# A change to a kernel

A Trainium2 kernel in Tile. Each change is traced through the code before it is run; then its result is given, and at the end why.

## The inputs

The reference program's inputs, by name, type and shape:

~~~text
x: float32 [64, 32, 256]
ctx_1024: float32 [64, 257, 256]
L0_xattn_Wq: float32 [256, 256]
L0_xattn_bq: float32 [256]
L0_xattn_Wk: float32 [256, 256]
L0_xattn_bk: float32 [256]
L0_xattn_Wv: float32 [256, 256]
L0_xattn_bv: float32 [256]
L0_xattn_Wo: float32 [256, 256]
L0_xattn_bo: float32 [256]
L0_attn_Wqkv: float32 [256, 768]
L0_attn_bqkv: float32 [768]
L0_attn_Wout: float32 [256, 256]
L0_attn_bout: float32 [256]
L0_attn_Wgate: float32 [256, 256]
L0_attn_bgate: float32 [256]
L0_attn_pos_bias: float32 [40, 16]
L0_ffn_w_gate: float32 [768, 256]
L0_ffn_w_up: float32 [768, 256]
L0_ffn_w_down: float32 [256, 768]
L1_xattn_Wq: float32 [256, 256]
L1_xattn_bq: float32 [256]
L1_xattn_Wk: float32 [256, 256]
L1_xattn_bk: float32 [256]
L1_xattn_Wv: float32 [256, 256]
L1_xattn_bv: float32 [256]
L1_xattn_Wo: float32 [256, 256]
L1_xattn_bo: float32 [256]
L1_attn_Wqkv: float32 [256, 768]
L1_attn_bqkv: float32 [768]
L1_attn_W1p: float32 [256, 64]
L1_attn_W2p: float32 [256, 64]
L1_attn_plucker_scale: float32 [16]
L1_attn_Wout: float32 [256, 256]
L1_attn_bout: float32 [256]
L1_ffn_w1_w: float32 [1024, 256]
L1_ffn_w1_s: float32 [1024]
L1_ffn_w2_w: float32 [1024, 256]
L1_ffn_w2_s: float32 [1024]
L1_ffn_h1_w: float32 [1024, 1024]
L1_ffn_h1_s: float32 [1024]
L1_ffn_h2_w: float32 [1024, 1024]
L1_ffn_h2_s: float32 [1024]
L1_ffn_w3_w: float32 [256, 1024]
L1_ffn_w3_s: float32 [256]
~~~

## The kernel

This version passes the check below. Parts that the changes do not touch are left out, as marked.

~~~python
from contextlib import ExitStack
from itertools import cycle
import numpy as np
import concourse.bass as bass
import concourse.tile as tile
from concourse import bass_isa, mybir
from concourse._compat import with_exitstack
from concourse.masks import make_identity
F32 = mybir.dt.float32
F32R = mybir.dt.float32r
I32 = mybir.dt.int32
I16 = mybir.dt.int16
AF = mybir.ActivationFunctionType
ALU = mybir.AluOpType
AX = mybir.AxisListType
PSUM = bass.MemoryType.PSUM
B, L, D, S = 64, 32, 256, 257
H, HD = 16, 16
NT = B * L
P = 128
NTILE = NT // P
NST = NTILE // 4
ST = 4 * P
SK = S - 1
F0 = 768
F1 = 1024
NEG = -1.0e30
MAGIC = 12582912.0
QMAX = 32767.0
EPS = 1e-5
_COLS = {}
# ... lines 32 to 39 left out
NCOL = _n
_ROWS = {n: i for i, n in enumerate(
    ("x0_bv", "x0_bo", "a0_bv", "a0_bo", "x1_bv", "x1_bo", "a1_bv", "a1_bo", "w3_s"))}
NROW = len(_ROWS)
F1_W = (("f1_w1", 2, F1), ("f1_w2", 2, F1), ("f1_h1", 8, F1), ("f1_h2", 8, F1), ("f1_w3", 8, D))
M_H8, M_H16, M_CAUSAL, M_BATCH, M_J = 0, 8, 24, 56, 60
NMASK = M_J + 96
def bc(ap, axis, n):
    a = ap.unsqueeze(axis)
    shape = list(a.shape)
    shape[axis] = n
    return a.to_broadcast(shape)
@with_exitstack
def tile_perceiver(ctx: ExitStack, tc: tile.TileContext, d: dict, out: bass.AP):
    nc = tc.nc
    const = ctx.enter_context(tc.tile_pool(name="const", bufs=1))
    small = ctx.enter_context(tc.tile_pool(name="small", bufs=3))
    ps = {}
    def psum_plan(stack, **bufs):
        ps.clear()
        for tag, n in bufs.items():
            ps[tag] = stack.enter_context(
                tc.tile_pool(name=f"ps_{tag}", bufs=n, space=PSUM, reuse_waits="tile")
            )
    def bank(tag):
        tag = tag if tag in ps else "mm"
        return ps[tag].tile([P, 512], F32, tag=tag, name=tag)
    hand_order = {nc.tensor.engine, nc.vector.engine, nc.scalar.engine, nc.gpsimd.engine}
    def mm_bank(i):
        return bank("mm") if i % 2 == 0 or "sc" not in ps else bank("sc")
    x = const.tile([P, NTILE, D], F32, tag="x", name="x")
    x_view = d["x"].rearrange("(t p) e -> p t e", p=P)
    def load_x(n):
        nc.sync.dma_start(x[:, 2 * n : 2 * n + 2, :], x_view[:, 2 * n : 2 * n + 2, :])
    load_x(0)
    cols = const.tile([P, NCOL], F32, tag="cols", name="cols")
    nc.scalar.dma_start(cols, d["cols"])
    masks = const.tile([P, NMASK], F32, tag="masks", name="masks")
    nc.scalar.dma_start(masks, d["masks"])
    upto_f1 = ExitStack()
    rowp = upto_f1.enter_context(tc.tile_pool(name="rowp", bufs=1))
    rows = rowp.tile([P, NROW, D], F32, tag="rows", name="rows")
    def load_rows(queue, a, b):
        queue.dma_start(
            rows[:, a:b].rearrange("p r e -> p (r e)"), d["rows"][a * D : b * D].partition_broadcast(P)
        )
    load_rows(nc.scalar, 0, 2)
    ident = const.tile([P, P], F32, tag="ident", name="ident")
    make_identity(nc, ident)
    eps = const.tile([P, 1], F32, tag="eps", name="eps")
    nc.gpsimd.memset(eps, EPS)
    mhalf = const.tile([P, 1], F32, tag="mhalf", name="mhalf")
    nc.gpsimd.memset(mhalf, -0.5)
    magic = const.tile([P, 1], F32, tag="magic", name="magic")
    nc.gpsimd.memset(magic, MAGIC)
    def col(name, i=0):
        a = _COLS[name][0] + i
        return cols[:, a : a + 1]
    def row(name):
        return rows[:, _ROWS[name], :]
    h8 = masks[:, M_H8 : M_H8 + 8]
# ... lines 101 to 105 left out
    h4 = const.tile([P, 4], F32, tag="h4", name="h4")
    nc.vector.tensor_tensor(h4, h8[:, 0:4], h8[:, 4:8], ALU.add)
    bias_of_head = {}
    for _b in ("x0_bk", "a0_bk", "a1_bk"):
        bh = const.tile([P, 2, 4], F32, tag=f"bh_{_b}", name=f"bh_{_b}")
# ... lines 111 to 113 left out
    x1_bvT = const.tile([P, 2], F32, tag="x1_bvT", name="x1_bvT")
    half_bg = const.tile([P, 2], F32, tag="half_bg", name="half_bg")
    a = _COLS["a0_bg"][0]
    nc.vector.tensor_scalar(half_bg, cols[:, a : a + 2], 0.5, None, ALU.mult)
    def load_w(pool, name, n, kt=2):
        w = pool.tile([P, kt, n], F32, tag=name, name=name)
        nc.sync.dma_start(w, d[name].rearrange("(k p) n -> p k n", p=P))
        return w
    def ln_stats(t0, n, tag):
        st6 = small.tile([P, n, 6], F32, tag=f"st6{tag}", name="st6", bufs=1)
        mv = small.tile([P, n, 2], F32, tag=f"mv{tag}", name="mv", bufs=2)
        for i in range(n):
            nc.vector.bn_stats(st6[:, i, :], x[:, t0 + i, :])
            nc.vector.bn_aggr(mv[:, i, :], st6[:, i, :])
        rstd = small.tile([P, n], F32, tag=f"rstd{tag}", name="rstd", bufs=2)
        nc.gpsimd.tensor_tensor(rstd, mv[:, :, 1], eps.to_broadcast([P, n]), ALU.add)
        nc.gpsimd.tensor_tensor(rstd, rstd, mhalf.to_broadcast([P, n]), ALU.pow)
        return mv, rstd
    def ln_transposed(pool, t0, stats, i0, dst):
        mv, rstd = stats
        xns = []
        for i in range(4):
            xn = pool.tile([P, D], F32, tag="xn", name="xn", bufs=3)
# ... lines 137 to 148 left out
    def proj_T(w, c0, src, i):
        pm = mm_bank(i)
        for k in range(2):
            nc.tensor.matmul(
                pm, lhsT=w[:, k, c0 : c0 + P], rhs=src[:, k, :], start=(k == 0), stop=(k == 1)
            )
        return pm
    def proj_qk(pool, w, c0, src, bias, tag):
        o = pool.tile([P, 2, ST], F32, tag=tag, name=tag, bufs=2)
        for m in range(2):
            pm = proj_T(w, c0 + m * P, src, m)
            nc.scalar.activation(o[:, m, :], pm, AF.Identity, bias=col(bias, m))
        return o
    def row2(pool, name):
        r2 = pool.tile([P, 2, D], F32, tag=f"r_{name}", name="row2", bufs=1)
        nc.gpsimd.tensor_copy(r2, bc(row(name), 1, 2))
        return r2
    def proj_v(w, c0, src, r2, vz):
        pm = bank("mm")
        for i in range(2):
# ... lines 169 to 181 left out
    def pair_scores(qT, kb, extra=None, mask=None):
        if "sc2" in ps:
            sc = ps["sc2"].tile([P, 2, 512], F32, tag="sc2", name="sc2")
        else:
            sc = ps["s4"].tile([P, 4, 512], F32, tag="s4", name="s4")[:, 0:2]
# ... lines 187 to 222 left out
    def pair_masked(pool, sc, mask, bufs=2):
        sm = pool.tile([P, 32, L], F32, tag="sm", name="sm", bufs=bufs)
        nc.vector.tensor_tensor(
            sm, sc.rearrange("p r (x s) -> p (r x) s", s=L), mask, ALU.add
        )
        return sm
    def pair_max(sm):
        mx = small.tile([P, 32], F32, tag="mx", name="mx")
        nc.vector.tensor_reduce(mx, sm, AX.X, ALU.max)
        return mx
    def pair_less(sm, mx, out=None):
        out = sm if out is None else out
        nc.vector.tensor_tensor(out, sm, bc(mx, 2, L), ALU.subtract)
    def pair_rec(pe):
        sums = small.tile([P, 32], F32, tag="sums", name="sums")
        nc.vector.tensor_reduce(sums, pe, AX.X, ALU.add)
        rec = small.tile([P, 32], F32, tag="rec2", name="rec2")
        nc.vector.reciprocal(rec, sums)
        return rec
    def pair_times(pe, rec):
        nc.vector.tensor_tensor(pe, pe, bc(rec, 2, L), ALU.mult)
        return pe
    def pair_turn(pool, pe):
        pt = pool.tile([P, 32, L], F32, tag="pt", name="pt", bufs=1)
        nc.vector.transpose(
            pt.rearrange("p x l -> p (x l)"), pe.rearrange("p x l -> p (x l)")
        )
        return pt
    def by_column(on_dve, dst, src, scale):
        if on_dve:
            nc.vector.tensor_scalar(dst, src, scale, None, ALU.mult)
        else:
            nc.scalar.activation(dst, src, AF.Copy, scale=scale)
    def pair_sums(pool, pb, vz, gate=None, tag="o"):
# ... lines 257 to 270 left out
        oT = pool.tile([P, 2, 2, P], F32, tag="oT2", name="oT2", bufs=2)
# ... lines 272 to 281 left out
        py = bank(tag)
# ... lines 283 to 289 left out
        py = py.rearrange("p (i e) -> p i e", i=2)
# ... lines 291 to 294 left out
    def absmax(dst, src):
        nc.vector.tensor_reduce(dst, src, AX.X, ALU.max, apply_absolute_value=True)
    def normalized(pool, n, stats):
        mv, rstd = stats
        xns = []
        for i in range(2):
            xn = pool.tile([P, D], F32, tag="xn", name="xn", bufs=4)
            nc.vector.tensor_scalar(
                xn, x[:, 2 * n + i, :], mv[:, i, 0:1], rstd[:, i : i + 1],
                ALU.subtract, ALU.mult,
            )
            xns.append(xn)
        return xns
    def transposed(xns, dst, mx=None):
        pt = bank("mm")
        for k in range(2):
            for i in range(2):
                nc.tensor.transpose(
                    pt[:, k * 2 * P + i * P : k * 2 * P + (i + 1) * P],
                    xns[i][:, k * P : (k + 1) * P], ident,
                )
        nc.scalar.copy(dst, pt.rearrange("p (k n) -> p k n", k=2))
        if mx is not None:
            absmax(mx, pt)
    def norm_T(pool, n, dst, mx=None):
        transposed(normalized(pool, n, ln_stats(2 * n, 2, "pr")), dst, mx)
    def proj2(w, c0, src):
        pm = bank("mm")
        for m in range(2):
            for k in range(2):
                nc.tensor.matmul(
                    pm[:, m * 2 * P : (m + 1) * 2 * P],
                    lhsT=w[:, k, c0 + m * P : c0 + (m + 1) * P], rhs=src[:, k, :],
                    start=(k == 0), stop=(k == 1),
                )
        return pm.rearrange("p (m n) -> p m n", m=2)
    def queries2(pool, w, c0, src, bias):
        return queries_from(pool, proj2(w, c0, src), bias)
    def queries_from(pool, pm, bias):
        q = pool.tile([P, 2, 2 * P], F32, tag="qT", name="qT", bufs=2)
        for m in range(2):
            nc.scalar.activation(q[:, m, :], pm[:, m], AF.Identity, bias=col(bias, m))
        return q
    def add_row2(n, name):
        xs = x[:, 2 * n : 2 * n + 2, :]
        nc.gpsimd.tensor_tensor(xs, xs, bc(row(name), 1, 2), ALU.add)
    j_lines = const.tile([P, P], F32, tag="j_lines", name="j_lines")
    own_head = const.tile([P, 8], F32, tag="own_head", name="own_head")
    def lines_matrices(pool):
        last = pool.tile([96, 6], F32, tag="last6", name="last6")
        nc.vector.tensor_reduce(
            last, jmat.rearrange("p (h c) -> p c h", c=6), AX.X, ALU.add, apply_absolute_value=True
        )
        place = pool.tile([96, 6], F32, tag="place", name="place")
        for c in range(6):
            nc.vector.tensor_copy(place[:, c : c + 1], last[:, 5 - c : 6 - c])
        to = pool.tile([96, 2, 2, 4, 8], F32, tag="to", name="to")
        nc.gpsimd.memset(to, 0.0)
        hh = h16.rearrange("p (m r h) -> p m r h", m=2, r=2)
        for r in range(2):
            for m in range(2):
                nc.vector.tensor_tensor(
                    to[:, r, m, :, 0:6], bc(hh[:, m, r], 2, 6), bc(place, 1, 4), ALU.mult
                )
        to = to.rearrange("p r m h c -> p (r m h c)")
        among = pool.tile([96, 2, 4], F32, tag="among", name="among")
        nc.vector.tensor_tensor(among, hh[:, :, 0], hh[:, :, 1], ALU.add)
        js = pool.tile([96, 96], F32, tag="js", name="js")
        nc.vector.tensor_scalar(js, jmat, col("plk")[:96], None, ALU.mult)
        yield
        pm = bank("mm")
        nc.tensor.matmul(pm[:96, :P], lhsT=js, rhs=to, start=True, stop=True)
        nc.tensor.matmul(
            pm[:, P : P + 8], lhsT=to, rhs=among.rearrange("p m h -> p (m h)"),
            start=True, stop=True,
        )
        half = pool.tile([96, P], F32, tag="half", name="half")
        nc.vector.tensor_copy(half, pm[:96, :P])
        nc.vector.tensor_copy(own_head, pm[:, P : P + 8])
        yield
        pm = bank("mm")
        nc.tensor.matmul(pm[:, :P], lhsT=to, rhs=half, start=True, stop=True)
        nc.vector.tensor_copy(j_lines, pm[:, :P])
    def inverse_root(pool, y, v):
        shape = list(v.shape)
        bits = pool.tile(shape, I32, tag="ir_b", name="ir_b")
# ... lines 381 to 384 left out
        t = pool.tile(shape, F32, tag="ir_t", name="ir_t")
        h = pool.tile(shape, F32, tag="ir_h", name="ir_h")
        nc.vector.tensor_scalar(h, v, -0.5, None, ALU.mult)
        for i in range(3):
# ... lines 389 to 391 left out
            if i == 0:
                yield
    def value_tiles(pool, n):
        vzs = []
        for i in range(n):
            vz = pool.tile([P, 2, 8, 3, HD], F32, tag=f"vz{i}", name=f"vz{i}", bufs=1)
            nc.gpsimd.memset(vz, 0.0)
            vzs.append(vz)
        return cycle(vzs)
    NF = F0 // P
    upto_x1 = ExitStack()
    w_f0 = upto_x1.enter_context(tc.tile_pool(name="w_f0", bufs=1, side="right"))
    wupT = w_f0.tile([P, 2, F0], F32, tag="wupT", name="wupT")
    wgtT = w_f0.tile([P, 2, F0], F32, tag="wgtT", name="wgtT")
    wdnT = w_f0.tile([P, NF, D], F32, tag="wdnT", name="wdnT")
    f0_xT = w_f0.tile([P, NST, 2, ST], F32, tag="f0_xT", name="f0_xT")
    f0_mx = w_f0.tile([P, NTILE // 2], F32, tag="f0_mx", name="f0_mx")
    def dequantize(pool):
        for name, dst, no, ni in (
            ("f0_gt", wgtT, F0, D), ("f0_up", wupT, F0, D), ("f0_dn", wdnT, D, F0),
        ):
            a = no // P
            w = pool.tile([P, a, ni], F32, tag="w", name="w", bufs=1)
            nc.sync.dma_start(w, d[name].rearrange("(a p) i -> p a i", p=P))
            nb = a * ni // 32
            wb = w.rearrange("p a (n e) -> p (a n) e", e=32)
            yield
            s = pool.tile([P, nb], F32, tag="s", name="s", bufs=1)
            nc.vector.tensor_reduce(s, wb, AX.X, ALU.max, apply_absolute_value=True)
            nc.vector.tensor_scalar(s, s, 1.0 / 7.0, 1e-12, ALU.mult, ALU.max)
            rs = pool.tile([P, nb], F32, tag="rs", name="rs", bufs=1)
            nc.vector.reciprocal(rs, s)
            yield
            nc.vector.tensor_tensor(wb, wb, bc(rs, 2, 32), ALU.mult)
            nc.vector.tensor_scalar(w, w, MAGIC, MAGIC, ALU.add, ALU.subtract)
            yield
            nc.vector.tensor_tensor(wb, wb, bc(s, 2, 32), ALU.mult)
            flat = dst.rearrange("p k n -> p (k n)")
            blocks = [(k, j) for k in range(ni // P) for j in range(a)]
            for n0 in range(0, len(blocks), 4):
                yield
                pt = bank("mm")
                for n, (k, j) in enumerate(blocks[n0 : n0 + 4]):
                    nc.tensor.transpose(
                        pt[:, n * P : (n + 1) * P], w[:, j, k * P : (k + 1) * P], ident
                    )
                nc.scalar.copy(flat[:, n0 * P : (n0 + 4) * P], pt)
    def scale_of(mx, tag, pre=None):
        *_, sr = scale_steps(mx, tag, pre)
        return sr
    def scale_steps(mx, tag, pre=None):
        m1 = small.tile([P, 1], F32, tag="m1", name="m1")
        nc.vector.tensor_reduce(m1, mx, AX.X, ALU.max)
        m2 = small.tile([P, 1], F32, tag="m2", name="m2")
        nc.gpsimd.partition_all_reduce(m2, m1, P, bass_isa.ReduceOp.max)
        yield
        s = small.tile([P, 1], F32, tag=f"s{tag}", name="s", bufs=1)
        if pre is not None:
            nc.vector.tensor_tensor(m2, m2, pre, ALU.mult)
        nc.vector.tensor_scalar(s, m2, 1.0 / QMAX, 1e-12, ALU.mult, ALU.max)
        r = small.tile([P, 1], F32, tag=f"r{tag}", name="r", bufs=1)
        nc.vector.reciprocal(r, s)
        if pre is not None:
            nc.vector.tensor_tensor(r, r, pre, ALU.mult)
        yield s, r
    with (
        ExitStack() as psx,
        tc.tile_pool(name="w_l0", bufs=1) as wp,
        tc.tile_pool(name="l0", bufs=1) as pool,
    ):
        psum_plan(psx, mm=4, o=2, sc2=1)
        NP2 = NTILE // 2
        c_view = d["ctx32T"].rearrange("(k p) n -> p k n", p=P)
        cTs = {}
        def load_c(n):
            if n < NP2:
                cTs[n] = wp.tile([P, 2, 2 * P], F32, tag="cT", name="cT", bufs=3)
                nc.sync.dma_start(cTs[n], c_view[:, :, n * 2 * P : (n + 1) * 2 * P])
        load_c(0)
        x0_wv = load_w(wp, "x0_wv", D)
        x0_wk = load_w(wp, "x0_wk", D)
        x0_wq = load_w(wp, "x0_wq", D)
        load_x(1)
# ... lines 475 to 478 left out
        load_x(3)
        load_rows(nc.sync, 2, NROW)
        posb = pool.tile([P, H, L], F32, tag="posb", name="posb")
        nc.sync.dma_start(posb.rearrange("p h s -> p (h s)"), d["posb"])
        _r = _ROWS["x1_bv"] * D
        nc.sync.dma_start(x1_bvT, d["rows"][_r : _r + D].rearrange("(m p) -> p m", p=P))
        a0_wqkv = load_w(wp, "a0_wqkv", 3 * D)
        a0_wg = load_w(wp, "a0_wg", D)
# ... lines 487 to 490 left out
        mask8 = pool.tile([P, 8, L], F32, tag="mask8", name="mask8")
        bias8 = pool.tile([P, 2, 4, L], F32, tag="bias8", name="bias8")
        def bias_heads():
            posr = posb.rearrange("p (m r h) s -> p m r h s", m=2, r=2)
            for r in range(2):
                rs = slice(64 * r, 64 * r + 64)
                for m in range(2):
                    nc.vector.tensor_tensor(
                        bias8[rs, m], posr[rs, m, r], bc(causal[rs], 1, 4), ALU.add
                    )
# ... lines 501 to 503 left out
        order += [("a", n) for n in range(3, 8)]
        jobs = [{"a": k == "a", "n": n} for k, n in order]
        NJ = len(jobs)
        def stats_of_job(w):
            w["stats"] = ln_stats(2 * w["n"], 2, "pr")
        def norm_job(w):
            w["xns"] = normalized(pool, w["n"], w["stats"])
            add_row2(w["n"], "a0_bo" if w["a"] else "x0_bo")
        def inputs_job(w):
            w["xT"] = pool.tile([P, 2, 2 * P], F32, tag="xT", name="xT", bufs=2)
            transposed(w["xns"], w["xT"])
        def values_job(w):
            w["vz"] = next(vzs)
            if w["a"]:
                proj_v(a0_wqkv, 2 * D, w["xT"], r2_a0, w["vz"])
            else:
                proj_v(x0_wv, 0, cTs[w["n"]], r2_x0, w["vz"])
        def queries_job(w):
            if w["a"]:
                w["qT"] = queries2(pool, a0_wqkv, 0, w["xT"], "a0_bq")
            else:
                w["qT"] = queries2(pool, x0_wq, 0, w["xT"], "x0_bq")
        def keys_products(w):
            if w["a"]:
                w["pk"] = proj2(a0_wqkv, D, w["xT"])
            else:
                w["pk"] = proj2(x0_wk, 0, cTs[w["n"]])
                load_c(w["n"] + 3)
        def keys_apart(w):
            kb = w["kb"] = pool.tile([P, 2, 8, 4, L], F32, tag="kb", name="kb", bufs=2)
            bh = bias_of_head["a0_bk" if w["a"] else "x0_bk"]
            for m in range(2):
                for h in range(4):
                    nc.scalar.activation(
                        kb[:, m, :, h, :], w["pk"][:, m].rearrange("p (b l) -> p b l", l=L),
                        AF.Identity, bias=bh[:, m, h : h + 1], scale=h4[:, h : h + 1],
                    )
        def gate_job(w):
            if w["a"]:
                w["gate"] = pool.tile([P, 2, 2 * P], F32, tag="gate", name="gate", bufs=4)
                pm = proj2(a0_wg, 0, w["xT"])
                for m in range(2):
                    nc.scalar.activation(
                        w["gate"][:, m, :], pm[:, m], AF.Tanh, bias=half_bg[:, m : m + 1], scale=0.5
                    )
        def scores_job(w):
            add = bias8.rearrange("p m h s -> p (m h s)") if w["a"] else mask8.rearrange("p x s -> p (x s)")
            sc = pair_scores(w["qT"], w["kb"], mask=(ident, add))
            w["sc"] = sc.rearrange("p r (x s) -> p (r x) s", s=L)
            w["mx"] = pair_max(w["sc"])
        def shift_job(w):
            w["pe"] = pool.tile([P, 32, L], F32, tag="sm", name="sm", bufs=2)
            pair_less(w["sc"], w["mx"], w["pe"])
        def weights_job(w):
            pair_times(w["pe"], pair_rec(w["pe"]))
            w["pt"] = pair_turn(pool, w["pe"])
        def spread_job(w, b0=0, b1=4, dve=()):
            if b0 == 0:
                w["pb"] = pool.tile([P, 32, 4, L], F32, tag="pb", name="pb", bufs=2)
            for b in range(b0, b1):
                by_column(b in dve, w["pb"][:, :, b, :], w["pt"], bmask[:, b : b + 1])
        def sums_job(w):
            w["oT"] = pair_sums(pool, w["pb"], w["vz"], w.get("gate"))
        def out_job(w):
            if w["a"]:
                pair_out(w["n"], w["oT"], a0_wo, scale=0.5)
            else:
                pair_out(w["n"], w["oT"], x0_wo)
        def exp_job(w):
            nc.scalar.activation(w["pe"], w["pe"], AF.Exp)
        def f0_input(w, step):
            n = w["n"]
            if step == 0:
                w["stats"] = ln_stats(2 * n, 2, "pf")
            elif step == 1:
                w["xns"] = normalized(pool, n, w["stats"])
            else:
                transposed(
                    w["xns"], f0_xT[:, n // 2, :, (n % 2) * 2 * P : (n % 2 + 1) * 2 * P],
                    f0_mx[:, n : n + 1],
                )
        def job(i):
            return jobs[i] if 0 <= i < NJ else None
        with tc.manual_schedule(engines=hand_order):
            vzs = value_tiles(pool, 4)
            r2_x0 = row2(pool, "x0_bv")
            stats_of_job(jobs[0])
            norm_job(jobs[0])
            for t in range(NJ):
                proj, soft, turn, sums, done = (job(t - k) for k in range(5))
                f0 = done is not None and done["a"]
                if t < 2:
                    values_job(proj)
                    keys_products(proj)
                if turn:
                    weights_job(turn)
# ... lines 600 to 609 left out
                inputs_job(proj)
                if sums and proj["a"]:
                    out_job(sums)
                if t >= 2:
                    values_job(proj)
                if soft:
                    shift_job(soft)
# ... lines 617 to 622 left out
                if job(t + 1):
                    norm_job(job(t + 1))
                queries_job(proj)
                if t >= 2:
                    keys_products(proj)
                keys_apart(proj)
                gate_job(proj)
                if sums and not proj["a"]:
                    out_job(sums)
                if t == 0:
                    nc.vector.tensor_copy(mask8, bc(causal, 1, 8))
                elif t == 1:
                    r2_a0 = row2(pool, "a0_bv")
                    warm = small.tile([P, 1], F32, tag="m2", name="warm")
                    nc.gpsimd.partition_all_reduce(warm, eps, P, bass_isa.ReduceOp.max)
                elif t == 2:
# ... lines 639 to 642 left out
                for _ in range(2 if 1 <= t <= 3 else 1):
                    next(dequantizing, None)
            for _ in dequantizing:
                pass
            j12, j13, j14, j15 = jobs[NJ - 4 :]
            weights_job(j14)
            sums_job(j13)
# ... lines 650 to 672 left out
            f0_input(j15, 2)
            sx, rx = scale_of(f0_mx, "x")
            for st in range(NST):
                xs = f0_xT[:, st].rearrange("p k n -> p (k n)")
                if st % 2 == 0:
                    nc.vector.tensor_scalar(xs, xs, rx, MAGIC, ALU.mult, ALU.add)
                else:
                    nc.scalar.activation(xs, xs, AF.Identity, bias=magic, scale=rx)
                nc.vector.tensor_scalar(xs, xs, MAGIC, sx, ALU.subtract, ALU.mult)
    w_l1 = upto_f1.enter_context(tc.tile_pool(name="w_l1", bufs=1, reuse_waits="tile"))
# ... lines 683 to 689 left out
    last_c = const.tile([P, 2, B], F32, tag="last_c", name="last_c")
# ... lines 691 to 695 left out
    wck_pool = checkp.enter_context(tc.tile_pool(name="wck", bufs=1, side="right", reuse_waits="tile"))
    lost_bits = rowp.tile([P, F1], I32, tag="lost_bits", name="lost_bits")
    nc.gpsimd.memset(lost_bits, 0)
    lost1 = small.tile([P, 1], F32, tag="lost1", name="lost1", bufs=1)
# ... lines 700 to 702 left out
    def weights_of(pool, tag, bufs, name, k, step):
        w = pool.tile([P, F1], F32, tag=tag, name=tag, bufs=bufs)
        nc.sync.dma_start(
            w.rearrange("p (k n) -> p k n", k=step),
            d[name].rearrange("(k p) n -> p k n", p=P)[:, k : k + step, :],
        )
        return w
    def or_bits(w):
        nc.vector.tensor_tensor(lost_bits, lost_bits, w.bitcast(I32), ALU.bitwise_or)
    def all_bits():
        nc.vector.tensor_scalar(lost_bits, lost_bits, 0xFFF, None, ALU.bitwise_and)
        nc.vector.tensor_reduce(lost1, lost_bits, AX.X, ALU.max)
    AHEAD = tuple(range(19, 52, 4))
    dram = upto_f1.enter_context(tc.tile_pool(name="x1_dram", bufs=1, space=bass.MemoryType.DRAM))
    kv_pool = upto_f1.enter_context(tc.tile_pool(name="kv", bufs=1, reuse_waits="tile"))
# ... lines 718 to 722 left out
    def ctx_of(pool, b, bufs):
        cts[b] = pool.tile([P, 2, S], F32, tag="ct", name="ct", bufs=bufs)
        nc.sync.dma_start(cts[b], ctx_v[:, :, b, :])
        return cts[b]
    def new_keys():
        return kv_pool.tile([P, 2, S], F32, tag="kb", name="kb", bufs=2)
    def new_values():
        return kv_pool.tile([P, 2, D], F32, tag="vb", name="vb", bufs=3)
    def keys_of(pm, ct, m):
        for k in range(2):
            nc.tensor.matmul(
                pm, lhsT=x1_wk[:, k, m * P : (m + 1) * P], rhs=ct[:, k, :],
                start=(k == 0), stop=(k == 1),
            )
    def biased_keys(kb, pm, m):
        nc.scalar.activation(kb[:, m, :], pm, AF.Identity, bias=col("x1_bk", m))
    def values_of(pm, ct):
        for c in range(2):
            for k in range(2):
                nc.tensor.matmul(
                    pm[:, c * D : (c + 1) * D], lhsT=ct[:, k, c * P : (c + 1) * P],
                    rhs=x1_wv[:, k, :], start=(k == 0), stop=(k == 1),
                )
    def keys(b):
        bs[b]["kb"] = new_keys()
        for m in range(2):
            pm = bank("mm")[:, :S]
            keys_of(pm, cts[b], m)
            biased_keys(bs[b]["kb"], pm, m)
    def values(b):
        vb = bs[b]["vb"] = new_values()
        pm = bank("mm")
        values_of(pm, cts[b])
        nc.vector.tensor_copy(vb.rearrange("p c e -> p (c e)"), pm)
    def ahead_products(i):
        ct = ctx_of(kv_pool, AHEAD[i], 2)
        pms = ahead[i]["pms"] = [bank("mm") for _ in range(3)]
        for m in range(2):
            keys_of(pms[m][:, :S], ct, m)
        values_of(pms[2], ct)
    def ahead_keys(i):
        kb = new_keys()
        for m in range(2):
            biased_keys(kb, ahead[i]["pms"][m][:, :S], m)
        dk = ahead[i]["k"] = dram.tile([P, 2, S], F32, tag=f"dk{i}", name="dk")
        nc.sync.dma_start(dk, kb)
    def ahead_values(i):
        vb = new_values()
        nc.scalar.copy(vb.rearrange("p c e -> p (c e)"), ahead[i]["pms"][2])
        dv = ahead[i]["v"] = dram.tile([P, 2, D], F32, tag=f"dv{i}", name="dv")
        nc.sync.dma_start(dv, vb)
    def ahead_kept(i):
        ahead_keys(i)
        ahead_values(i)
    last_v = dram.tile([B, D], F32, tag="last_v", name="last_v")
    ps4 = ExitStack()
    psum_plan(ps4, pp=4)
    def wide():
        return ps["pp"].tile([P, 2, ST], F32, tag="pp", name="pp")
    def low(t):
        return t.bitcast(I16).rearrange("p (n two) -> p n two", two=2)[:, :, 0]
    with tc.tile_pool(name="f0", bufs=1, reuse_waits="tile") as pool:
        xT = f0_xT
        NC = 2 * NF
        g = pool.tile([P, NF, NT], F32, tag="g", name="g")
        u = pool.tile([P, NF, NT], F32, tag="u", name="u")
        def chunk(t, c):
            return t[:, c // 2, (c % 2) * 1024 : (c % 2 + 1) * 1024]
        def project(w, t, c, mx):
            m, n2 = c // 2, c % 2
            pm = wide()
            for i in range(2):
                for k in range(2):
                    nc.tensor.matmul(
                        pm[:, i, :], lhsT=w[:, k, m * P : (m + 1) * P],
                        rhs=xT[:, 2 * n2 + i, k, :], start=(k == 0), stop=(k == 1),
                    )
            pm = pm.rearrange("p i n -> p (i n)")
            nc.scalar.copy(chunk(t, c), pm)
            absmax(mx[:, c : c + 1], pm)
        mx = small.tile([P, NC], F32, tag="mx_g", name="mx", bufs=1)
        for c in range(NC):
            project(wgtT, g, c, mx)
            or_bits(weights_of(wck_pool, "wck", 2, *chunks[c]))
        checkp.close()
        sigp = ExitStack()
        sig_pool = sigp.enter_context(tc.tile_pool(name="sig", bufs=1, side="right", reuse_waits="tile"))
        sg, rg = scale_of(mx, "g")
        mxu = small.tile([P, NC], F32, tag="mx_u", name="mx", bufs=1)
        mxh = small.tile([P, NC], F32, tag="mx_h", name="mx", bufs=1)
        mxo = small.tile([P, NC], F32, tag="mx_o", name="mx", bufs=1)
        sigs = {}
        def round_gate(c):
            nc.scalar.activation(chunk(g, c), chunk(g, c), AF.Identity, bias=magic, scale=rg)
        def sigmoid(c):
            sigs[c] = sig_pool.tile([P, 1024], F32, tag="sig", name="sig", bufs=2)
            nc.scalar.activation(sigs[c], low(chunk(g, c)), AF.Sigmoid, scale=sg)
        def gate_product(c):
            sig, gm = sigs[c], chunk(g, c)
            nc.vector.tensor_scalar(sig, sig, 192.0, 192.0 + 65535.0 / 65536.0, ALU.add, ALU.min)
            nc.vector.scalar_tensor_tensor(gm, sig, 192.0, low(gm), ALU.subtract, ALU.mult)
        def gate_max(c):
            absmax(mxh[:, c : c + 1], chunk(g, c))
        def gate_step(c):
            gate_product(c)
            if c + 2 < NC:
                round_gate(c + 2)
            if c + 1 < NC:
                sigmoid(c + 1)
            gate_max(c)
        with tc.manual_schedule(engines=hand_order):
# ... lines 834 to 844 left out
            ps4 = ExitStack()
            psum_plan(ps4, mm=6, o=2)
            def round_up(c):
                nc.scalar.activation(chunk(u, c), chunk(u, c), AF.Identity, bias=magic, scale=ru)
            def round_h(c):
                nc.scalar.activation(chunk(g, c), chunk(g, c), AF.Identity, bias=magic, scale=rh)
            def product(c):
                um = chunk(u, c)
                nc.vector.tensor_tensor(um, low(chunk(g, c)), low(um), ALU.mult)
                absmax(mxo[:, c : c + 1], um)
# ... lines 855 to 877 left out
            def keep_next():
                nonlocal n_kept
                ahead_kept(n_kept)
                n_kept += 1
                if n_kept + 1 < len(AHEAD):
                    ahead_products(n_kept + 1)
# ... lines 884 to 893 left out
            shu = small.tile([P, 1], F32, tag="shu", name="shu", bufs=1)
            nc.vector.tensor_tensor(shu, sh, su, ALU.mult)
            so, ro = scale_of(mxo, "o", shu)
            def tokens(q):
                return u[:, :, q * 2 * P : (q + 1) * 2 * P]
            def round_out(q):
                if q == 0:
                    nc.vector.tensor_scalar(tokens(q), tokens(q), ro, MAGIC, ALU.mult, ALU.add)
                else:
                    nc.scalar.activation(tokens(q), tokens(q), AF.Identity, bias=magic, scale=ro)
            def unbias(q):
                nc.vector.tensor_scalar(tokens(q), tokens(q), MAGIC, None, ALU.subtract)
# ... lines 906 to 963 left out
    w_f1a = ctx.enter_context(tc.tile_pool(name="w_f1a", bufs=1, side="right", reuse_waits="tile"))
    f1_first = {}
    def parts_of(hl, src):
        nc.scalar.copy(hl[:, 0, :], src)
        nc.vector.tensor_tensor(hl[:, 1, :], src, hl[:, 0, :].bitcast(F32), ALU.subtract)
    first_x = ctx.enter_context(
        tc.tile_pool(name="f1_x", bufs=1, side="right", reuse_waits="tile")
    ).tile([P, 2, 2, ST], F32R, tag="f1_x0", name="f1_x0")
    with tc.tile_pool(name="x1", bufs=1, reuse_waits="tile") as pool:
        h2m = pool.tile([P, 2], F32, tag="h2m", name="h2m")
        nc.vector.tensor_reduce(h2m, h8.rearrange("p (r h) -> p h r", h=2), AX.X, ALU.add)
        h2one = pool.tile([P, 2], F32, tag="h2one", name="h2one")
        nc.vector.tensor_scalar(h2one, h2m, 4.0, None, ALU.mult)
        ctx_next = iter(not_ahead[2:])
        def load_ctx():
            b = next(ctx_next, None)
            if b is not None:
                ctx_of(pool, b, 5)
        ts = [{} for _ in range(NTILE)]
        def spread2(t):
            i = t % 2
            qb = pool.tile([P, 2, 4, 2, L], F32, tag="qb", name="qb", bufs=2)
            for m in range(2):
                nc.vector.tensor_tensor(
                    qb[:, m],
                    bc(qTs[t // 2][:, m, i * P : (i + 1) * P].rearrange("p (b l) -> p b l", b=4), 2, 2),
                    bc(bc(h2m, 1, 4), 3, L),
                    ALU.mult,
                )
            ts[t]["qb"] = qb
        def stats_of(n):
            qTs[n] = ln_stats(2 * n, 2, "pr")
        def normalize(n):
            qTs[n] = normalized(pool, n, qTs[n])
            add_row2(n, "x1_bo")
        def inputs(n):
            xT = pool.tile([P, 2, 2 * P], F32, tag="xT", name="xT", bufs=1)
            transposed(qTs[n], xT)
            qTs[n] = xT
        def queries(n):
            qTs[n] = queries2(kv_pool, x1_wq, 0, qTs[n], "x1_bq")
        def scores(b):
            w = bs[b]
            qb, kb = ts[b // 4]["qb"], w["kb"]
            sc = ps["s4"].tile([P, 4, 512], F32, tag="s4", name="s4")
# ... lines 1009 to 1018 left out
        def maxima(b):
            w = bs[b]
            w["nm"] = small.tile([P, 4], F32, tag="nm", name="nm", bufs=3)
            nc.vector.tensor_reduce(w["nm"], w["sc"][:, :, :S], AX.X, ALU.max, negate=True)
            w["pe"] = pool.tile([P, 4, S], F32, tag="pe", name="pe", bufs=2)
            w["sums"] = small.tile([P, 4], F32, tag="sums4", name="sums", bufs=3)
        def exps(b, r0, r1):
            w = bs[b]
            for r in range(r0, r1):
                nc.scalar.activation(
                    w["pe"][:, r, :], w["sc"][:, r, :S], AF.Exp, bias=w["nm"][:, r : r + 1],
                    accum_out=w["sums"][:, r : r + 1],
                )
        def weights(b):
            w = bs[b]
            pe, t, j = w["pe"], b // 4, b % 4
            rec = small.tile([P, 4], F32, tag="rec4", name="rec", bufs=3)
# ... lines 1036 to 1040 left out
            if j == 0:
                ts[t]["px"] = pool.tile([P, H], F32, tag="px", name="px", bufs=2)
# ... lines 1043 to 1048 left out
        def turn(b):
            pe = bs[b]["pe"]
            pT = pool.tile([P, 2, 4, P], F32, tag="pT", name="pT", bufs=1)
# ... lines 1052 to 1077 left out
        def last_row(t):
            vx = pool.tile([P, D], F32, tag="vx", name="vx", bufs=2)
            for j in range(4):
                nc.sync.dma_start(
                    vx[j * L : (j + 1) * L, :], last_v[4 * t + j, :].partition_broadcast(L)
                )
            ts[t]["vx"] = vx
        def close_sums(t):
            w = ts[t]
            w["tmp"] = pool.tile([P, H, HD], F32, tag="tmpx", name="tmpx", bufs=1)
# ... lines 1088 to 1091 left out
            w["o1"] = pool.tile([P, 2, 4, L], F32, tag="o1", name="o1", bufs=1)
# ... lines 1093 to 1101 left out
        def close_turn(t):
            w = ts[t]
            pt = bank("mm")
            for k in range(2):
                nc.tensor.transpose(
                    pt[:, k * P : (k + 1) * P],
                    w["tmp"].rearrange("p h e -> p (h e)")[:, k * P : (k + 1) * P],
                    ident,
                )
            w["oT"] = pool.tile([P, 2, P], F32, tag="oT", name="oT", bufs=1)
# ... lines 1112 to 1115 left out
        def close_out(t):
            py = bank("mm")
            for k in range(2):
                nc.tensor.matmul(
                    py[:, :D], lhsT=ts[t]["oT"][:, k, :], rhs=x1_wo[:, k, :],
                    start=(k == 0), stop=(k == 1),
                )
            nc.vector.tensor_tensor(x[:, t, :], py[:, :D], x[:, t, :], ALU.add)
        raws = {}
        def last_weights(i):
            if i < len(chunks):
                raws[i] = weights_of(pool, "raw", 2, *chunks[i])
            if i > 2 * NF:
                name, k, _ = chunks[i - 1]
                or_bits(raws[i - 1])
                if name in ("f1_w1", "f1_w2"):
                    if k == 0:
                        f1_first[name] = w_f1a.tile([P, 2, F1], F32R, tag=name, name=name)
                    nc.scalar.copy(f1_first[name][:, k, :], raws[i - 1])
            if i == len(chunks):
                all_bits()
        spread2(0)
        for _ in range(5):
            load_ctx()
        vzs = value_tiles(pool, 2)
        NP = 2 * H
        NP2 = NTILE // 2
        lns = []
        for i in range(2):
            ln = pool.tile([P, 2, H, 8], F32, tag=f"ln{i}", name=f"ln{i}")
            nc.gpsimd.memset(ln, 0.0)
            lns.append(ln)
        r2 = row2(pool, "a1_bv")
        jobs = [{} for _ in range(NP2)]
        def a1_stats(n):
            jobs[n]["stats"] = ln_stats(2 * n, 2, "pr")
        def a1_normalize(n):
            w = jobs[n]
            w["xns"] = normalized(pool, n, w["stats"])
            add_row2(n, "a1_bo")
            w["xT"] = pool.tile([P, 2, 2 * P], F32, tag="xT2", name="xT2", bufs=1)
        def points(n):
            w = jobs[n]
            p1 = pool.tile([P, 2, 2, 2, 16], F32, tag="p1", name="p1")
            p2 = pool.tile([P, 2, 2, 2, 16], F32, tag="p2", name="p2")
            pm = bank("mm")
            for i in range(2):
                for k in range(2):
# ... lines 1164 to 1172 left out
        def lines(n):
            w = jobs[n]
            p1, p2 = w["points"]
            a = p1.rearrange("p i r m (h c) -> p (i r m h) c", c=4)
# ... lines 1177 to 1179 left out
            tmp = pool.tile([P, NP, 6], F32, tag="lt", name="lt")
# ... lines 1181 to 1192 left out
            w["ss"] = pool.tile([P, NP], F32, tag="ss", name="ss", bufs=1)
            nc.vector.tensor_reduce(w["ss"], tmp, AX.X, ALU.add)
        def unit_lines(n):
            w = jobs[n]
            ss = w["ss"]
            nc.vector.tensor_scalar(ss, ss, 1e-24, None, ALU.max)
            rn = pool.tile([P, NP], F32, tag="rn", name="rn", bufs=1)
            yield from inverse_root(pool, rn, ss)
            lv = w["ln"].rearrange("p i h c -> p (i h) c")[:, :, 0:6]
            nc.vector.tensor_tensor(lv, lv, bc(rn, 2, 6), ALU.mult)
        def lines_T(n):
            w = jobs[n]
            pt = bank("mm")
            for i in range(2):
                nc.tensor.transpose(
                    pt[:, i * P : (i + 1) * P], w["ln"][:, i].rearrange("p h c -> p (h c)"), ident
                )
            w["lT"] = pool.tile([P, 2 * P], F32, tag="lT", name="lT", bufs=1)
            nc.scalar.copy(w["lT"], pt[:, : 2 * P])
        def lines_J(n):
            w = jobs[n]
            pj = bank("mm")
            nc.tensor.matmul(pj[:, : 2 * P], lhsT=j_lines, rhs=w["lT"], start=True, stop=True)
            w["jT"] = pool.tile([P, 2 * P], F32, tag="jT", name="jT", bufs=1)
            nc.scalar.copy(w["jT"], pj[:, : 2 * P])
        def spread_J(n, h0, h1, dve=()):
            w = jobs[n]
            if h0 == 0:
                w["jb"] = pool.tile([P, 8, 8, L], F32, tag="jb", name="jb", bufs=1)
            for h in range(h0, h1):
                by_column(
                    h in dve, w["jb"][:, :, h, :], w["jT"].rearrange("p (b l) -> p b l", b=8),
                    own_head[:, h : h + 1],
                )
        def a1_keys(n, m):
            w = jobs[n]
            if m == 0:
                w["kb"] = pool.tile([P, 2, 8, 4, L], F32, tag="kb2", name="kb2", bufs=1)
# ... lines 1231 to 1241 left out
        def a1_queries(n):
            w = jobs[n]
            w["qT"] = queries_from(kv_pool, proj2(a1_wqkv, 0, w["xT"]), "a1_bq")
        def a1_values(n):
            w = jobs[n]
            w["vz"] = next(vzs)
            proj_v(a1_wqkv, 2 * D, w["xT"], r2, w["vz"])
        def a1_scores(n):
            w = jobs[n]
            sc = pair_scores(w["qT"], w["kb"], (w["lT"], w["jb"]))
            w["pe"] = pair_masked(pool, sc, mask0)
        def a1_spread(n, b0, b1, dve=()):
            w = jobs[n]
            if b0 == 0:
                w["pb"] = pool.tile([P, 32, 4, L], F32, tag="pb", name="pb", bufs=1)
            for b in range(b0, b1):
                by_column(b in dve, w["pb"][:, :, b, :], w["pt"], bmask[:, b : b + 1])
        firsts = {}
        def first_xT(n, i):
            if i == 0:
                firsts[n] = ln_stats(2 * n, 2, "pr")
            elif i == 1:
                firsts[n] = normalized(pool, n, firsts[n])
            else:
                xT = pool.tile([P, 2, 2 * P], F32, tag="xT", name="xT", bufs=1)
                transposed(firsts[n], xT)
                for k in range(2):
                    parts_of(first_x[:, k, :, n * 2 * P : (n + 1) * 2 * P], xT[:, k, :])
# ... lines 1270 to 1315 left out
        def on_act(n, k):
            if k in (6, 7):
                spread_J(n, 4 * (k - 6), 4 * (k - 5))
            elif k == 9:
                nc.scalar.activation(jobs[n]["pe"], jobs[n]["pe"], AF.Exp)
            elif k in (12, 13):
                a1_spread(n, 2 * (k - 12), 2 * (k - 11))
# ... lines 1323 to 1463 left out
    MF = F1 // P
    out_v = out.rearrange("(t p) e -> p t e", p=P)
    lost2 = small.tile([P, 1], F32, tag="lost2", name="lost2", bufs=1)
    nc.gpsimd.partition_all_reduce(lost2, lost1, P, bass_isa.ReduceOp.max)
    flag = small.tile([P, 1], I32, tag="flag", name="flag", bufs=1)
# ... lines 1469 to 1471 left out
    def load_w3_s(pool):
        w3_s = pool.tile([P, D], F32, tag="w3_s", name="w3_s")
        nc.scalar.dma_start(
            w3_s, d["rows"][_ROWS["w3_s"] * D : (_ROWS["w3_s"] + 1) * D].partition_broadcast(P)
        )
        return w3_s
    def add_out(pool, t, po, w3_s):
        y = pool.tile([P, D], F32, tag="y", name="y", bufs=2)
        nc.vector.tensor_tensor(y, po[:, :D], w3_s, ALU.mult)
        nc.vector.tensor_tensor(y, y, x[:, t, :], ALU.add)
        nc.sync.dma_start(out_v[:, t, :], y)
    def feed_forward_exact(ctx):
        psum_plan(ctx, tr=2, mm=4, o=2)
        wp = ctx.enter_context(tc.tile_pool(name="w_f1", bufs=1))
        pool = ctx.enter_context(tc.tile_pool(name="f1", bufs=1))
        w3_s = load_w3_s(wp)
        w = dict(f1_first)
        for name, kt, n in F1_W[2:]:
            w[name] = wp.tile([P, kt, n], F32R, tag=name, name=name)
            v = d[name].rearrange("(k p) n -> p k n", p=P)
            step = F1 // n
            for k in range(0, kt, step):
                c = pool.tile([P, step, n], F32, tag="raw", name="raw", bufs=2)
                nc.sync.dma_start(c, v[:, k : k + step, :])
                nc.any.tensor_copy(w[name][:, k : k + step, :], c)
        def mm2(pm, w, k0, c0, hl, n, kt):
            for k in range(kt):
                for part in range(2):
                    nc.tensor.matmul(
                        pm, lhsT=w[:, k, c0 : c0 + P], rhs=hl[k][:, part, :],
                        start=(k == 0 and part == 0), stop=(k == kt - 1 and part == 1),
                    )
        def split(src, dst):
            nc.vector.tensor_copy(dst[:, 0, :], src)
            nc.vector.tensor_tensor(dst[:, 1, :], src, dst[:, 0, :].bitcast(F32), ALU.subtract)
        def parts():
            return pool.tile([P, 2, ST], F32R, tag="hl", name="hl", bufs=15)
        def input_of(st):
            mv, rstd = ln_stats(4 * st, 4, "st")
            xns = []
            for i in range(4):
                xn = pool.tile([P, D], F32, tag="xn", name="xn", bufs=4)
# ... lines 1514 to 1519 left out
            for k in range(2):
# ... lines 1521 to 1525 left out
                hl = pool.tile([P, 2, ST], F32R, tag="xT", name="xT", bufs=2)
# ... lines 1527 to 1530 left out
        for st in range(NST):
# ... lines 1532 to 1534 left out
            for m in range(MF):
# ... lines 1536 to 1539 left out
                sl = pool.tile([P, ST], F32, tag="sl", name="sl", bufs=2)
# ... lines 1541 to 1547 left out
            for name, sc in (("f1_h1", "h1_s"), ("f1_h2", "h2_s")):
                hn = []
                for m in range(MF):
                    pm = bank("mm")
                    mm2(pm, w[name], 0, m * P, h, ST, MF)
                    g = pool.tile([P, ST], F32, tag="sl", name="g", bufs=2)
# ... lines 1554 to 1568 left out
    def feed_forward(ctx):
        psum_plan(ctx, tr=2, mm=2, sc=2, o=2)
        wp = ctx.enter_context(tc.tile_pool(name="w_f1", bufs=1))
        pool = ctx.enter_context(tc.tile_pool(name="f1", bufs=1))
        w3_s = load_w3_s(wp)
        w = {name: load_w(wp, name, n, kt=kt) for name, kt, n in F1_W}
        for st in range(NST):
            xT = pool.tile([P, 2, ST], F32, tag="xT", name="xT", bufs=1)
            ln_transposed(pool, 4 * st, ln_stats(4 * st, 4, "st"), 0, xT)
            h = pool.tile([P, MF, ST], F32, tag="h", name="h", bufs=2)
            for m in range(MF):
                pa = proj_T(w["f1_w1"], m * P, xT, 0)
                sl = pool.tile([P, ST], F32, tag="sl", name="sl", bufs=2)
# ... lines 1582 to 1586 left out
            for name, sc in (("f1_h1", "h1_s"), ("f1_h2", "h2_s")):
                hn = pool.tile([P, MF, ST], F32, tag="h", name="h", bufs=2)
# ... lines 1589 to 1611 left out
def _masks():
    m = np.zeros((P, NMASK), np.float32)
    p = np.arange(P)
    m[p, M_H8 + p // HD] = 0.25
    m[p[:96], M_H16 + p[:96] // 6] = 1.0
    m[:, M_CAUSAL : M_CAUSAL + L] = np.where(np.arange(L)[None] <= (p % L)[:, None], 0.0, NEG)
    m[p, M_BATCH + p // L] = 1.0
    for c, sign in enumerate((1.0, -1.0, 1.0, 1.0, -1.0, 1.0)):
        for h in range(H):
            m[6 * h + c, M_J + 6 * h + 5 - c] = sign
    return m
def _layout(a):
    T = np.ascontiguousarray
# ... lines 1625 to 1661 left out
def kernel(**inputs):
# ... lines 1663 to 1666 left out
    for name, a in _layout({k: np.asarray(v) for k, v in inputs.items()}).items():
        a = np.ascontiguousarray(a)
        arrays[f"in_{name}_dram"] = a
        aps[name] = nc.dram_tensor(
            f"in_{name}_dram", a.shape, mybir.dt.from_np(a.dtype), kind="ExternalInput"
        ).ap()
    out = nc.dram_tensor("out_0_dram", (NT, D), F32, kind="ExternalOutput").ap()
# ... lines 1674 to 1678 left out
~~~

## The check

Each version is built for the chip and then run in the instruction-level simulator with its race detector on. The run must end, and the outputs must be finite and agree with the reference within bounds. A version can fail by a data race, a semaphore race, a deadlock, NaN or inf, wrong values, a read of memory that it has not written, or a refusal by the build. The simulator fills memory that was never written with NaN and refuses most reads of bytes that still belong to an earlier tile. Tile gives a tile its slot at its first write; tiles of one tag take their slots in the order in which the code first writes them, while other ready work may be reordered; a deadlock over slots is found when the kernel is built.

## Change 1, to the kernel above

~~~diff
--- before.py
+++ after.py
@@ -83,11 +83,12 @@
         queue.dma_start(
             rows[:, a:b].rearrange("p r e -> p (r e)"), d["rows"][a * D : b * D].partition_broadcast(P)
         )
-    load_rows(nc.scalar, 0, 2)
     ident = const.tile([P, P], F32, tag="ident", name="ident")
     make_identity(nc, ident)
     eps = const.tile([P, 1], F32, tag="eps", name="eps")
     nc.gpsimd.memset(eps, EPS)
+    ones = const.tile([P, 1], F32, tag="ones", name="ones")
+    nc.gpsimd.memset(ones, 1.0)
     mhalf = const.tile([P, 1], F32, tag="mhalf", name="mhalf")
     nc.gpsimd.memset(mhalf, -0.5)
     magic = const.tile([P, 1], F32, tag="magic", name="magic")
@@ -391,11 +392,11 @@
             nc.vector.scalar_tensor_tensor(y, t, 1.5, y, ALU.add, ALU.mult)
             if i == 0:
                 yield
-    def value_tiles(pool, n):
+    def value_tiles(pool, n, engine):
         vzs = []
         for i in range(n):
             vz = pool.tile([P, 2, 8, 3, HD], F32, tag=f"vz{i}", name=f"vz{i}", bufs=1)
-            nc.gpsimd.memset(vz, 0.0)
+            engine.memset(vz, 0.0)
             vzs.append(vz)
         return cycle(vzs)
     NF = F0 // P
@@ -436,15 +437,23 @@
                         pt[:, n * P : (n + 1) * P], w[:, j, k * P : (k + 1) * P], ident
                     )
                 nc.scalar.copy(flat[:, n0 * P : (n0 + 4) * P], pt)
-    def scale_of(mx, tag, pre=None):
-        *_, sr = scale_steps(mx, tag, pre)
+    def scale_of(mx, tag, pre=None, by_pe=True):
+        *_, sr = scale_steps(mx, tag, pre, by_pe)
         return sr
-    def scale_steps(mx, tag, pre=None):
+    def scale_steps(mx, tag, pre=None, by_pe=True):
         m1 = small.tile([P, 1], F32, tag="m1", name="m1")
         nc.vector.tensor_reduce(m1, mx, AX.X, ALU.max)
         m2 = small.tile([P, 1], F32, tag="m2", name="m2")
-        nc.gpsimd.partition_all_reduce(m2, m1, P, bass_isa.ReduceOp.max)
-        yield
+        if by_pe:
+            dg = row("x0_bv")[:, :P]
+            nc.vector.tensor_scalar(dg, ident, m1, None, ALU.mult)
+            pm = bank("o")
+            nc.tensor.matmul(pm[:, :P], lhsT=ones.to_broadcast([P, P]), rhs=dg, start=True, stop=True)
+            yield
+            nc.vector.tensor_reduce(m2, pm[:, :P], AX.X, ALU.max)
+        else:
+            nc.gpsimd.partition_all_reduce(m2, m1, P, bass_isa.ReduceOp.max)
+            yield
         s = small.tile([P, 1], F32, tag=f"s{tag}", name="s", bufs=1)
         if pre is not None:
             nc.vector.tensor_tensor(m2, m2, pre, ALU.mult)
@@ -471,6 +480,7 @@
         x0_wv = load_w(wp, "x0_wv", D)
         x0_wk = load_w(wp, "x0_wk", D)
         x0_wq = load_w(wp, "x0_wq", D)
+        load_rows(nc.sync, 0, 2)
         load_x(1)
         load_c(1)
         x0_wo = load_w(wp, "x0_wo", D)
@@ -585,10 +595,11 @@
         def job(i):
             return jobs[i] if 0 <= i < NJ else None
         with tc.manual_schedule(engines=hand_order):
-            vzs = value_tiles(pool, 4)
-            r2_x0 = row2(pool, "x0_bv")
+            vzs = value_tiles(pool, 4, nc.vector)
             stats_of_job(jobs[0])
             norm_job(jobs[0])
+            inputs_job(jobs[0])
+            r2_x0 = row2(pool, "x0_bv")
             for t in range(NJ):
                 proj, soft, turn, sums, done = (job(t - k) for k in range(5))
                 f0 = done is not None and done["a"]
@@ -607,7 +618,8 @@
                     f0_input(done, 1)
                 if soft:
                     scores_job(soft)
-                inputs_job(proj)
+                if t > 0:
+                    inputs_job(proj)
                 if sums and proj["a"]:
                     out_job(sums)
                 if t >= 2:
@@ -633,14 +645,12 @@
                     nc.vector.tensor_copy(mask8, bc(causal, 1, 8))
                 elif t == 1:
                     r2_a0 = row2(pool, "a0_bv")
-                    warm = small.tile([P, 1], F32, tag="m2", name="warm")
-                    nc.gpsimd.partition_all_reduce(warm, eps, P, bass_isa.ReduceOp.max)
-                elif t == 2:
+                elif t == 3:
                     bias_heads()
                     lines_of = lines_matrices(pool)
                 elif t in (5, 6, 7):
                     next(lines_of, None)
-                for _ in range(2 if 1 <= t <= 3 else 1):
+                for _ in range(2 if t == 4 else 1):
                     next(dequantizing, None)
             for _ in dequantizing:
                 pass
@@ -807,7 +817,7 @@
         checkp.close()
         sigp = ExitStack()
         sig_pool = sigp.enter_context(tc.tile_pool(name="sig", bufs=1, side="right", reuse_waits="tile"))
-        sg, rg = scale_of(mx, "g")
+        sg, rg = scale_of(mx, "g", by_pe=False)
         mxu = small.tile([P, NC], F32, tag="mx_u", name="mx", bufs=1)
         mxh = small.tile([P, NC], F32, tag="mx_h", name="mx", bufs=1)
         mxo = small.tile([P, NC], F32, tag="mx_o", name="mx", bufs=1)
@@ -1137,7 +1147,7 @@
         spread2(0)
         for _ in range(5):
             load_ctx()
-        vzs = value_tiles(pool, 2)
+        vzs = value_tiles(pool, 2, nc.gpsimd)
         NP = 2 * H
         NP2 = NTILE // 2
         lns = []
~~~

### Trace

1. Hunks in order.
 - Setup: `load_rows(nc.scalar, 0, 2)` goes. `ones` [P,1] is added to `const` and set by a gpsimd memset to 1.0.
 - `value_tiles` takes an engine for its memset.
 - `scale_of`/`scale_steps`: a `by_pe` path writes `rows[:, 0, :P]` (as `dg`), takes one `bank("o")`, runs one matmul and one DVE reduce into `m2`.
 - L0 loads: `load_rows(nc.sync, 0, 2)` follows `x0_wq`.
 - Loop prologue: DVE memsets of four vz; `inputs_job(jobs[0])` before `r2_x0`.
 - Loop: `inputs_job(proj)` only for t > 0.
 - Tail of the loop: the `warm` reduce goes; `bias_heads` and `lines_of` move from t=2 to t=3; a second dequantize step is left only at t=4.
 - f0: `scale_of(mx, "g", by_pe=False)`.
 - x1: `value_tiles(pool, 2, nc.gpsimd)`.

2. Moved row load. Who reads rows 0 and 1 first? Row 0 is `x0_bv`, row 1 `x0_bo`. `add_row2(n, "x0_bo")` is reached in `norm_job(jobs[0])`, and `row2(pool, "x0_bv")` comes after it. Both are traced after the new `load_rows(nc.sync, 0, 2)`, so the DMA is the recorded writer. The later `load_rows(nc.sync, 2, NROW)` covers rows 2 to 8, with no overlap. `x1_bvT` reads DRAM, not `rows`. Closed.

3. `ones`. [P,1] fp32 on GpSimd in SBUF is legal, and it is written before every use. The growth is a few dozen bytes per partition at most; no total can be formed from the printed parts.

4. DVE memset of vz. Each tile is [P,2,8,3,16] fp32 in SBUF, tags `vz0` to `vz3`, bufs=1. The memsets come first on the DVE in hand order, with no dependency. `proj_v` is partly left out, but its writes into vz follow the memset in trace order, so Tile orders them. The x1 call passes `nc.gpsimd`, as the code had. Both printed callers pass the new argument.

5. Prologue. `inputs_job(jobs[0])` needs `w["xns"]`, set by `norm_job(jobs[0])` on the line above. It takes one mm bank of four, does four transposes into columns 0-511, then `nc.scalar.copy` frees it. With t=0 the code then runs `values_job` (one mm bank), `keys_products` (one mm bank, held to `keys_apart`), and `queries_job` (one mm bank). At most three or four are live, each with its reader earlier or next in program order. The xT tag has bufs=2: job 0 takes the first slot, job 1 at t=1 the second, job 2 at t=2 waits for job 0's readers, all traced in t=0. `jobs[0]` skips the in-loop call exactly once, so `queries_job(proj)` finds `w["xT"]`. Job 0 must be an x job, since an a job needs attention output; its values and keys come from `cTs[0]`, loaded by `load_c(0)`.

6. GpSimd order in the prologue: the `rstd` pair, `add_row2`, then the `r2_x0` copy. Could `add_row2` overwrite x before `normalized` has read it? The read is traced first, so the write waits for it. Could `values_job` at t=0 see `r2_x0` unset? The copy is traced before the loop. No cycle: the GpSimd work waits on a sync DMA and DVE reads only.

7. `bias_heads` at t=3. When is `bias8` first read? Only `scores_job` of an "a" job reads it, at t = index + 1. Lines 501-503 hide the head of `order`. The bound comes from the data: a-job n reads x after `out_job` of x-job n, which runs for `sums = job(t-3)`, so x0 is finished at t=3 at the earliest. An a-job's statistics cannot be traced usefully before then, and its scores come at t ≥ 4. `bias_heads` at the end of t=3 therefore precedes that read. `lines_of` is bound at t=3 and first stepped at t=5, 6, 7. Closed.

8. Dequantize steps. For each of three names: three yields plus one per group of four blocks. gt and up: a=6, ni/P=2, 12 blocks, 3 groups. dn: a=2, ni/P=6, 12 blocks, 3 groups. That is 18 yields, 19 segments. Before: 16 + 3 = 19 steps in the loop. Now: 16 + 1 = 17. Are the last two groups of `wdnT` lost? No: `for _ in dequantizing: pass` runs segments 18 and 19, and `bank("mm")` is still in the plan.

9. Removal of `warm`. Its result was never read in the printed lines; it took a turn in the tag `m2`, which has three buffers from `small`. No wait depended on it.

10. The PE path's arithmetic. `dg[p, j] = ident[p, j] * m1[p]`, a diagonal. The Trainium skill defines a matmul as `lhsT.T @ rhs`: with all-ones lhsT, out[i, j] = sum over p of dg[p, j] = m1[j] on every partition i. The reduce over 128 columns gives the maximum on all partitions, as the all-reduce did. One nonzero term per sum times 1.0 keeps the value. Output [128,128] fp32 uses 512 bytes of a 2 KiB bank, and `start=True` clears it first. Only those 128 columns are read.

11. Operand legality. `tensor_scalar` with a [P,1] fp32 scalar m1 is a DVE form already used by `normalized`. lhsT is `ones.to_broadcast([P, P])`: dim 0 steps partitions and the later dim has step 0 along the partition, which fits the start/step/count form of an operand. Both matmul operands are fp32. The reduce reads one PSUM input into SBUF. No printed line refuses it.

12. Does `dg` destroy a live value? `x0_bv` is named only at `row2(pool, "x0_bv")`, read long before the first `scale_of`. `rows` lives in `rowp` under `upto_f1`, which also holds `kv_pool`, used by `ahead_products` in the f0 phase, so it is open at `scale_of(mxo, "o", shu)`. Later calls rewrite `dg` after the earlier matmul's read, which Tile orders as write after read. The f1 code reads `w3_s` through its own DMA.

13. Which plan is active at each call? `scale_of(f0_mx, "x")`: plan mm=4, o=2, sc2=1, so tag o exists. `scale_of(mx, "g", by_pe=False)`: plan pp=4, where `bank("o")` would fall to a missing "mm"; the flag avoids it. `scale_of(mxo, "o", shu)`: after `psum_plan(ps4, mm=6, o=2)`. Where the scales for u and h are made is left out (834-844, 855-877, 884-893); a default call before the new plan would raise a key error, but no printed line shows one. `round_up` and `round_h`, which consume them, stand after the plan.

14. The held bank. The matmul is before the first `yield`, the reduce after it. A stepwise caller keeps one o bank of two across the yield; `keep_next` uses mm through `ahead_products`. `scale_of` runs straight through, so PE, then DVE, with no cycle. Hidden o users in f0 cannot be counted.

15. Weighing: no fault is met in the printed lines. The riskiest new access is `bank("o")` in f0, closed for the printed calls by `by_pe=False` and `psum_plan(ps4, mm=6, o=2)`. Next is `dg` over `x0_bv`, closed by the early `row2`. The forecast is a pass, with doubt left on the unseen scale calls.

Verdict before the run: it passes the check (chance of passing: 82 in 100).

### Result

The version passed the check.

## Why change 1 passed

A near version deadlocked:

~~~text
DeadlockException: Deadlock detected!
Tile mm_3484 (needed by I-3485, InstMatmult from kernel.py::451) is waiting for a slot of tag 'mm' (without tag= or offset=, a tile's tag is its name) of pool 'ps_mm' (bufs=6); all of that tag's slots are held by mm_3437, mm_3438, mm_3439, mm_3469, mm_3470, mm_3471.
Tile ct_3576 (needed by I-3577, InstDMACopy from kernel.py::735) is waiting for a slot of tag 'ct' (without tag= or offset=, a tile's tag is its name) of pool 'kv' (bufs=2); all of that tag's slots are held by ct_3510, ct_3543.
If the tiles on a line above must be live at the same time, raise bufs= for their tag or give some of them another tag.
[cut]
~~~

From that version to this one:

~~~diff
--- before.py
+++ after.py
@@ -448,5 +448,5 @@
             dg = row("x0_bv")[:, :P]
             nc.vector.tensor_scalar(dg, ident, m1, None, ALU.mult)
-            pm = bank("mm")
+            pm = bank("o")
             nc.tensor.matmul(pm[:, :P], lhsT=ones.to_broadcast([P, P]), rhs=dg, start=True, stop=True)
             yield
~~~

The new PE path needs a PSUM bank while the f0 phase keeps all of `mm` busy, and `pm = bank("o")` is what keeps it right. Under `psum_plan(ps4, mm=6, o=2)`, `ahead_products` takes `[bank("mm") for _ in range(3)]`. `keep_next` drains one set and issues the set at `n_kept + 1`, so two sets, 2 x 3 = 6 banks, can be outstanding.

The near version differs only in `pm = bank("mm")`. Its message shows `mm_3484`, needed by a matmult at the line of the ones matmul in `scale_steps`, waiting while two groups of three tiles hold all six slots. Those are likely two `ahead_products` sets, freed by the copies in `ahead_kept`. Those copies likely stand, in the `hand_order` schedule, behind work that needs the scale; the lines that place them are left out. The `ct` wait follows: `ct_3510` and `ct_3543` likely await products queued behind the blocked matmul.

The message gives the rule: a tile waits until a slot of its tag is free. Tag `o` has its own two banks and `ahead_products` takes none. In the f0 gate call, where the plan is only `pp=4`, `by_pe=False` avoids both tags.

On a chip. No chip run of this version is shown, and a pass in the simulator leaves that open.

The trace in hindsight. The forecast was right. Steps 13 and 14 decide it: they check which plan is active and note that `keep_next` uses `mm` through `ahead_products`. Step 14 stops short of the count that matters: 3 banks per `ahead_products`, two sets outstanding, 6 of `mm=6`, so under this plan and order no bank of `mm` is free for the new path. That is an omission. Two details of the trace are false without changing the forecast. Step 10 says that `start=True` clears the bank, but it clears the written bits and not the data, and the matmul then overwrites its columns. Step 6 says that the GpSimd work waits on a DMA and DVE reads only, but the `rstd` pair also waits for the DVE's write of `mv`. The recount of step 8 holds: 18 yields, 19 segments, 16 + 1 = 17 steps in the loop, two left over. Steps 4, 7, 13 and 14 rested partly on left-out lines; the pass settles for the simulator the doubts about hidden scale calls and hidden `o` users.

To carry over. When a change adds a PSUM tile inside a hand-ordered phase, count the banks of its tag already held by results whose draining copies come later, and check that the active plan leaves one free.
